# Conditioned LSTM, residual RNN, gated GELU experts and an output LSTM

A Trainium2 kernel in raw Bass, and a series of changes to it. Each change is traced through the code, then its result is given.

The kernel gives each engine its own program, and semaphores make every order between engines. With T = 256 there are four passes of 64 trips and a drain of 32 trips (`body_a`). In each trip of a pass the first LSTM takes one step, the RNN takes the step one 32-step block behind it once there is one, and the experts of block i - 1 are spread over pass i, where the drain counts as pass 4 and has no LSTM step. An expert group goes from TensorE into `up_ps`, then as a biased copy into `u`, through a Square, two GpSimd steps and a Tanh in `inner`, into `hid`, and by a second product into `down_ps`, which is evacuated into `y`. After the drain the gate is computed in `bulk` and `gs`, and a second LSTM runs while the remaining expert blocks finish.

## The inputs

The reference program's inputs, by name, type and shape:

~~~text
x: float32 [8, 256, 256]
cond_1024: float32 [8, 256]
L0_cond_Wx: float32 [256, 1024]
L0_cond_Wh: float32 [256, 1024]
L0_cond_b: float32 [1024]
L1_cond_Wx: float32 [256, 256]
L1_cond_Wh: float32 [256, 256]
L1_cond_b: float32 [256]
L2_cond_gate_w: float32 [768, 4]
L2_cond_gate_b: float32 [4]
L2_cond_time_w: float32 [256, 8]
L2_cond_time_b: float32 [8]
L2_cond_ew1: float32 [4, 256, 1024]
L2_cond_eb1: float32 [4, 1024]
L2_cond_ew2: float32 [4, 1024, 256]
L2_cond_eb2: float32 [4, 256]
L2_cond_sw1: float32 [256, 1024]
L2_cond_sb1: float32 [1024]
L2_cond_sw2: float32 [1024, 256]
L2_cond_sb2: float32 [256]
L3_cond_Wx: float32 [256, 1024]
L3_cond_Wh: float32 [256, 1024]
L3_cond_b: float32 [1024]
~~~

## The kernel

This version passes the check below. Parts that the changes do not touch are left out, as marked.

~~~python
from contextlib import ExitStack
import concourse.bass as bass
from concourse import mybir
F32 = mybir.dt.float32
F16 = mybir.dt.float16
I32 = mybir.dt.int32
ALU = mybir.AluOpType
ACT = mybir.ActivationFunctionType
AX_X = mybir.AxisListType.X
P = 128
HALVES = 2
GATES = 4
PARTS = 2
GATE_COLUMN = (3, 1, 0, 2)
CANDIDATE = 3
BLOCK = 32
PASS = 2 * BLOCK
GROUP = 2
SPREAD = 44
PRODUCTS_SLOT = 8
TANH_SCALE = 0.7978845608028654
CUBIC = 0.044715
H_SCALE = 256.0
W_TOP = 2.0 ** 14
def cond_residual_kernel(nc, x, cond_1024, L0_Wx, L0_Wh, L0_b, L1_Wx, L1_Wh, L1_b, gate_w, gate_b, time_w, time_b,
                         ew1, eb1, ew2, eb2, sw1, sb1, sw2, sb2, L3_Wx, L3_Wh, L3_b, out):
    B, T, D = x.shape
    E, _, H = ew1.shape
    assert D == HALVES * P and B == 8 and T % PASS == 0 and L0_Wh.shape == (D, GATES * D)
    PASSES = T // PASS
    BLOCKS = T // BLOCK
    TOK = BLOCK * B
    COLS = HALVES * B
    NE = E + 1
    TILES = H // P
    GPE = TILES // GROUP
    GROUPS = NE * GPE
    THIRD = T // 3
    SPANS = ((0, THIRD), (THIRD, 2 * THIRD), (2 * THIRD, T))
    FILLS = HALVES * GATES // 2
    BANK = 2 * TOK
    assert BANK == 512 and GROUP * TOK == BANK and HALVES * TOK == BANK
    XTILES = TOK // P
    LAG = 3
# ... lines 45 to 50 left out
    MM_PER_ITEM = GROUP * HALVES
    MMS = len(items) * MM_PER_ITEM
# ... lines 53 to 63 left out
        def matmuls(self, w):
            return [n for n in range(MMS) if n * self.width // MMS == w]
    SLOW, FAST, MIDDLE = Window(PASS), Window(BLOCK), Window(SPREAD)
    ROWS = {}
# ... lines 68 to 72 left out
    NROWS = at
    with ExitStack() as ctx:
        def sb(name, shape, dt=F32):
            return ctx.enter_context(nc.sbuf_tensor(name, shape, dt))
        def psum(name):
            return ctx.enter_context(nc.psum_tensor(name, [P, 512], F32))
        def sem(name):
            return ctx.enter_context(nc.semaphore(name))
# ... lines 81 to 148 left out
        y_dram = nc.dram_tensor("expert_out", [BLOCKS, 1 + NE, P, BANK], F32, kind="Internal").ap()
# ... lines 150 to 167 left out
        down_done, y_evac, y_masked, y_shared = sem("down_done"), sem("y_evac"), sem("y_masked"), sem("y_shared")
        g_dve, g_act, g_pe, g_chain, g_shifted = (
            sem(n) for n in ("gate_dve", "gate_act", "gate_pe", "gate_chain", "gate_shifted"))
        wb_ready = sem("wb_ready")
        y_loaded = sem("y_loaded")
        x2_part, x2_sum = sem("x2_part"), sem("x2_sum")
        x3_ready, out_ps, out_ready, stored = sem("x3_ready"), sem("out_ps"), sem("out_ready"), sem("stored")
        block = ctx.enter_context(nc.Block())
        def column(name, n=0):
            return vec[:, ROWS[name] + n:ROWS[name] + n + 1]
        def columns(name, n, start=0):
            return vec[:, ROWS[name] + start:ROWS[name] + start + n]
        def cond_T():
            return columns("cond", COLS).rearrange("p (b h) -> p h b", h=HALVES)
        LAID = 8
        Z_COLS = GATES * PARTS * B
        assert LAID * Z_COLS == 512 and BLOCK % LAID == 0
        def z_of(slot, m):
            first = slot % LAID * Z_COLS
            return z_banks[m][:, first:first + Z_COLS].rearrange("p (g a b) -> p g a b", a=PARTS, b=B)
        def lstm_at(i):
            return not (isinstance(i, int) and i == PASSES)
        def rnn_at(i, s):
            if isinstance(i, int) and not 0 <= PASS * i + s - BLOCK < T:
                return None
            t = s - BLOCK
            return t % BLOCK, (t // BLOCK) % 2, i * PASS + t, 2 * i + t // BLOCK
        def experts_a(i, s):
            if isinstance(i, int) and i == 0:
                return None
            if isinstance(i, int) and i == PASSES:
                return FAST, s, PASSES - 1
            return SLOW, s, i - 1
        FIRST_H3 = 20
        def experts_b(s):
            c = PASSES + s // SPREAD
            return (MIDDLE, s % SPREAD, c) if c < BLOCKS else None
        LOAD_SLOT = 24
        assert all(SPREAD * (c - PASSES + 1) < BLOCK * (c - 2) + LOAD_SLOT for c in range(PASSES, BLOCKS))
        def combine(ops, on, n, parity, k):
# ... lines 208 to 219 left out
            base = y_back[E].rearrange(flat) if k == 1 else acc
            ops.tensor_tensor(acc, base, part[:].rearrange(flat), ALU.add).then_inc(x2_sum, 1)
        @block.sync
        def _(sp):
            def at(v):
                return v if isinstance(v, int) else sp.snap(v)
            def load_x(n):
                t, taken = at(n % BLOCKS * BLOCK), at(n)
                if not isinstance(n, int) or n > 0:
                    sp.wait_ge(xT_ps, taken)
                for j in range(XTILES):
                    half = B // XTILES
                    sp.dma_start(x_rows[:, j, :], x[half * j:half * (j + 1), bass.ds(t, BLOCK), :]
                                 ).then_inc(x_in, 16)
# ... lines 234 to 252 left out
            for e in range(NE):
# ... lines 254 to 256 left out
                sp.dma_start(down_w[:, e], w2.rearrange("(j p) n -> p j n", p=P)).then_inc(expert_dma[e], 16)
            sp.dma_start(gate_w_sb[:], gate_w.rearrange("(k p) n -> p k n", p=P)).then_inc(gate_params_in, 16)
            sp.dma_start(time_w_sb[:], time_w.rearrange("(k p) n -> p k n", p=P)).then_inc(gate_params_in, 16)
            sp.dma_start(gate_b_sb[:], gate_b.rearrange("(a n) -> a n", a=1)).then_inc(gate_params_in, 16)
            sp.dma_start(time_b_sb[:], time_b.rearrange("(a n) -> a n", a=1)).then_inc(gate_params_in, 16)
            sp.wait_ge(wh_split, 1)
            sp.wait_ge(h0_z, 1)
            sp.dma_start(wh[:], L3_Wh.rearrange("(k p) n -> p k n", p=P)).then_inc(wh_in, 16)
            def store_experts(win, w, c):
                for e in range(NE):
                    if w == win.out[e]:
# ... lines 268 to 277 left out
            def body_a(i):
                for s in range(PASS if lstm_at(i) else BLOCK):
                    if lstm_at(i) and s % BLOCK == 0:
                        load_x(2 * i + s // BLOCK + 1)
                    if experts_a(i, s) is not None:
                        store_experts(*experts_a(i, s))
            body_a(0)
            with sp.Fori(1, PASSES) as i:
                body_a(i)
            sp.wait_ge(xz_ps, FILLS * (BLOCKS + 1))
            sp.dma_start(wx[:], L3_Wx.rearrange("(k p) n -> p k n", p=P)).then_inc(wx_in, 16)
            body_a(PASSES)
            def load_block(n):
                if n > 0:
                    sp.wait_ge(x2_sum, E * n)
                for e in range(NE):
                    sp.wait_ge(expert_dma[e], 32 + 16 * (n + 1))
                for e in range(NE):
                    sp.dma_start(y_back[e].rearrange("p t h b -> p (t h b)"), y_dram[n, 1 + e]).then_inc(y_loaded, 16)
            def store(n):
                t = n * BLOCK
                sp.wait_ge(out_ready, n + 1)
                half = B // XTILES
                for j in range(XTILES):
                    sp.dma_start(out[half * j:half * (j + 1), t:t + BLOCK, :],
                                 out_rows[:, j, :]).then_inc(stored, 16)
# ... lines 304 to 319 left out
        def _(pe):
            def mm(out_ap, lhsT, rhs, start, stop):
                return nc.tensor.matmul(out_ap, lhsT, rhs, start=start, stop=stop, skip_group_check=True)
            def tb(ap):
                return ap.rearrange("p (t b) -> p t b", b=B)
            def gate_column(gate, m):
                return GATE_COLUMN[gate] * D + m * P
            def transposes(n):
                pe.wait_ge(x_in, 16 * XTILES * (n + 1))
                for k in range(HALVES):
                    for j in range(XTILES):
                        last = nc.tensor.transpose(bulk[0][:, (XTILES * k + j) * P:(XTILES * k + j + 1) * P],
                                                   x_rows[:, j, k * P:(k + 1) * P], ident[:])
                last.then_inc(xT_ps, 1)
            def x_product(fill, r, rhs):
                j, k = r // HALVES, r % HALVES
                m, gate = fill // 2, 2 * (fill % 2) + j
                c = gate_column(gate, m)
                last = mm(tb(bulk[fill % 2][:, j * TOK:(j + 1) * TOK]), wx[:, k, c:c + P], rhs[:, :, k, :],
                          k == 0, k == HALVES - 1)
                if r == 2 * HALVES - 1:
                    last.then_inc(xz_ps, 1)
            def lay_xz(parity, slot, lstm, steps):
                if not (isinstance(steps, int) and steps == 0):
                    pe.wait_ge(zs_ready, HALVES * steps)
                for m in range(HALVES):
                    out_z = z_banks[m][:].rearrange("p (n a b) -> p n a b", a=PARTS, b=B)[:, :, 0]
                    mm(out_z, ident_z[:, lstm], xz[:, parity, m, slot:slot + LAID].rearrange("p t g b -> p (t g) b"),
                       True, False)
# ... lines 349 to 360 left out
            def first_h(bank, n):
                c = gate_column(n % GATES, n // GATES)
                for k in range(HALVES):
                    last = mm(bank[:, n * B:(n + 1) * B], wh[:, k, c:c + P], cond_T()[:, k], k == 0, k == 1)
                if n == GATES * HALVES - 1:
                    last.then_inc(h0_z, 1)
            def rnn_step(slot, parity, done, c):
                if slot == 0:
                    pe.wait_ge(rnn_x_ready, c + 1)
                    for m in range(HALVES):
                        for k in range(HALVES):
                            last = mm(tb(bulk[1][:, m * TOK:(m + 1) * TOK]), wx1[:, k, m * P:(m + 1) * P],
                                      rnn_x[:, parity, :, k, :], k == 0, k == 1)
                    last.then_inc(rnn_xz_ps, 1)
                pe.wait_ge(rnn_h_ready, done + 1)
                for k in range(HALVES):
                    for m in range(HALVES):
                        for a in range(PARTS):
                            last = mm(z1[:, m * PARTS * B:(m + 1) * PARTS * B], wh1_16[:, a, k, m * P:(m + 1) * P],
                                      rnn_h16[:, k].rearrange("p a b -> p (a b)"), k == m == a == 0, k == a == 1)
                last.then_inc(rnn_z_ready, 1)
            def expert_products(win, w, c):
                for n in win.matmuls(w):
                    kind, q = items[n // MM_PER_ITEM]
                    r = n % MM_PER_ITEM
                    e, g = q // GPE, q % GPE
                    if kind == "up":
                        if r == 0 and q == 0:
                            pe.wait_ge(x1_ready, c + 1)
                        if r == 0 and q >= 2:
                            pe.wait_ge(u_ready, GROUPS * c + q - 1)
                        j, k = r // HALVES, r % HALVES
                        last = mm(tb(up_ps[q % 2][:, j * TOK:(j + 1) * TOK]),
                                  up_w[:, e, k, (GROUP * g + j) * P:(GROUP * g + j + 1) * P],
                                  x1[:, bass.ds(c * BLOCK, BLOCK), k, :], k == 0, k == 1)
                        if r == MM_PER_ITEM - 1:
                            last.then_inc(up_done, 1)
                    else:
                        if r == 0:
                            pe.wait_ge(hid_ready, GROUPS * c + q + 1)
                            if g == 0 and e > 0:
                                pe.wait_ge(y_evac, 2 * (NE * c + e))
# ... lines 403 to 410 left out
            pe.wait_ge(consts, 2)
            nc.tensor.transpose(up_ps[0][:, 0:NROWS], rows[0:NROWS, :], ident[0:NROWS, 0:NROWS]).then_inc(vec_ps, 1)
            transposes(0)
            pe.wait_ge(vec_ready, 1)
# ... lines 415 to 419 left out
            for fill in range(FILLS):
                if fill >= 2:
                    pe.wait_ge(xz_ready, fill - 1)
                for r in range(2 * HALVES):
                    x_product(fill, r, xT[:, 0])
# ... lines 425 to 434 left out
            def next_products(n, slot, rhs, with_rnn):
                fill, r = divmod(slot - PRODUCTS_SLOT, 5)
                if 0 <= fill < FILLS and r < 4:
                    if r == 0:
                        if fill == 1 and with_rnn is not None:
                            pe.wait_ge(rnn_xz_ready, with_rnn + 1)
                        if fill >= 2:
                            pe.wait_ge(xz_ready, FILLS * n + fill - 1)
                    x_product(fill, r, rhs)
            def body_a(i):
                for s in range(PASS if lstm_at(i) else BLOCK):
                    slot, parity = s % BLOCK, s // BLOCK
                    if lstm_at(i):
                        lstm_step(PASS * i + s, 1, slot)
                    if isinstance(i, int) and i == 0 and 0 <= s - FIRST_H3 < GATES * HALVES:
                        if s == FIRST_H3:
                            pe.wait_ge(wh_in, 32)
                        first_h(up_ps[0], s - FIRST_H3)
                    if slot == 0:
                        pe.wait_ge(xz_ready, FILLS * (2 * i + parity + 1))
                    r = rnn_at(i, s)
                    if r is not None:
                        rnn_step(*r)
                    if lstm_at(i):
                        n = 2 * i + parity + 1
                        if slot == 2:
                            transposes(n)
                        if slot == PRODUCTS_SLOT:
                            pe.wait_ge(xT_ready, n + 1)
                        next_products(n, slot, xT[:, 1 - parity], None if r is None else r[3])
                    if experts_a(i, s) is not None:
                        expert_products(*experts_a(i, s))
                    if lstm_at(i):
                        if slot == BLOCK - 1:
                            pe.wait_ge(xz_ready, FILLS * (n + 1))
                            lay_xz(1 - parity, 0, 0, PASS * i + s + 1)
                        elif slot % LAID == LAID - 1:
                            lay_xz(parity, slot + 1, 0, PASS * i + s + 1)
            body_a(0)
            for e in range(NE):
                pe.wait_ge(expert_dma[e], 32)
            pe.wait_ge(h0_added, 2)
            with pe.Fori(1, PASSES) as i:
                body_a(i)
            body_a(PASSES)
            pe.wait_ge(gate_params_in, 64)
            pe.wait_ge(rnn_xz_ready, BLOCKS)
            pe.wait_ge(g_dve, 1)
            for n in range(3 * HALVES):
                mm(bulk[0][0:B, 0:E], gate_in[:, n // HALVES, n % HALVES, :], gate_w_sb[:, n, :], n == 0, False)
            mm(bulk[0][0:B, 0:E], ones[0:1, 0:B], gate_b_sb[0:1, :], False, True)
            for n in range(HALVES):
                mm(bulk[1][0:B, 0:2 * E], silu[:, n * B:(n + 1) * B], time_w_sb[:, n, :], n == 0, False)
            mm(bulk[1][0:B, 0:2 * E], ones[0:1, 0:B], time_b_sb[0:1, :], False, True).then_inc(g_pe, 1)
            pe.wait_ge(g_dve, 2)
            mm(bulk[0][:, 0:E * B], ones[0:B, :], spread[:].rearrange("p e b -> p (e b)"), True, True).then_inc(g_pe, 1)
            XB = BLOCKS + 1
            pe.wait_ge(wx_in, 32)
            pe.wait_ge(x2_sum, E)
            for fill in range(FILLS):
                if fill >= 2:
                    pe.wait_ge(xz_ready, FILLS * XB + fill - 1)
                for r in range(2 * HALVES):
                    x_product(fill, r, x2[:, 0])
# ... lines 499 to 510 left out
            for s in range(T):
# ... lines 512 to 514 left out
                if slot == 0:
                    pe.wait_ge(xz_ready, FILLS * (XB + n + 1))
                if slot == 1 and n > 0:
                    out_transposes(n - 1)
# ... lines 519 to 528 left out
                elif slot == BLOCK - 1 and not last_block:
                    pe.wait_ge(xz_ready, FILLS * (XB + n + 2))
                    lay_xz(1 - parity, 0, 1, T + s + 1)
            out_transposes(BLOCKS - 1)
        @block.scalar
        def _(act):
            def lstm_gates(step, n):
                for m in range(HALVES):
                    act.wait_ge(zs_ready, HALVES * step + m + 1)
                    nc.scalar.activation(cell[:, m, 1:1 + GATES].rearrange("p g b -> p (g b)"),
                                         zs[:, m].rearrange("p g b -> p (g b)"), ACT.Tanh,
                                         scale=unscale[:, n:n + 1]).then_inc(gates_ready, 1)
            def lstm_cell(step):
                for m in range(HALVES):
                    act.wait_ge(cell_ready, HALVES * step + m + 1)
                    nc.scalar.activation(tanh_c[:, m], cell[:, m, 0], ACT.Tanh, scale=0.5).then_inc(cell_tanh, 1)
            def rnn_step(slot, parity, done, c):
                if slot == BLOCK // 2 and not (isinstance(c, int) and c == 0):
                    act.wait_ge(x1_ready, c)
                act.wait_ge(rnn_zs_ready, done + 1)
                nc.scalar.activation(rnn_h[:, parity, slot], rnn_zs[:], ACT.Tanh).then_inc(rnn_tanh, 1)
            def expert_steps(win, w, c):
                for q in range(GROUPS):
                    if w == win.tanh[q]:
                        act.wait_ge(poly_done, GROUPS * c + q + 1)
                        nc.scalar.activation(inner[:, q % 2], inner[:, q % 2], ACT.Tanh,
                                             scale=TANH_SCALE).then_inc(th_done, 1)
                for e in range(NE):
                    if w == win.out[e]:
                        act.wait_ge(down_done, NE * c + e + 1)
                        act.wait_ge(expert_dma[e], 32 + 16 * c)
                        for m in range(HALVES):
                            bias = column("eb2", HALVES * e + m) if e < E else column("sb2", m)
                            nc.scalar.activation(y[:, e, :, m, :],
                                                 down_ps[:, m * TOK:(m + 1) * TOK].rearrange("p (t b) -> p t b", b=B),
                                                 ACT.Identity, bias=bias, scale=0.5).then_inc(y_evac, 1)
                for q in range(GROUPS):
                    if w == win.up[q]:
                        act.wait_ge(up_done, GROUPS * c + q + 1)
                        if q >= 4:
                            act.wait_ge(hid_ready, GROUPS * c + q - 3)
                        e, g = q // GPE, q % GPE
                        for j in range(GROUP):
                            bias = column("eb1", e * TILES + g * GROUP + j) if e < E else column("sb1", g * GROUP + j)
                            last = nc.scalar.activation(u[:, q % 4, j * TOK:(j + 1) * TOK],
                                                        up_ps[q % 2][:, j * TOK:(j + 1) * TOK], ACT.Identity, bias=bias)
                        last.then_inc(u_ready, 1)
                        act.wait_ge(u_ready, GROUPS * c + q + 1)
                        if q >= 2:
                            act.wait_ge(hid_ready, GROUPS * c + q - 1)
                        nc.scalar.activation(inner[:, q % 2], u[:, q % 4], ACT.Square,
                                             scale=CUBIC ** 0.5).then_inc(sq_ready, 1)
            act.wait_ge(vec_ready, 1)
            nc.scalar.activation(silu[:], columns("cond", COLS), ACT.Sigmoid).then_inc(g_act, 1)
            def body_a(i):
                for s in range(PASS if lstm_at(i) else BLOCK):
                    if lstm_at(i):
                        lstm_gates(PASS * i + s, 0)
                    r = rnn_at(i, s)
                    if r is not None:
                        rnn_step(*r)
                    if lstm_at(i):
                        lstm_cell(PASS * i + s)
                    if experts_a(i, s) is not None:
                        expert_steps(*experts_a(i, s))
# ... lines 594 to 596 left out
            body_a(PASSES)
            act.wait_ge(g_shifted, 1)
            nc.scalar.activation(gs[:, 12:16], gs[:, 8:12], ACT.Exp).then_inc(g_act, 1)
            for s in range(T):
# ... lines 601 to 605 left out
        def _(dve):
            chained = [0]
            def then(ins):
                chained[0] += 1
                ins.then_inc(g_chain, 1)
                dve.wait_ge(g_chain, chained[0])
            def find_max(n, w):
                nc.vector.tensor_reduce(w_max[:, n:n + 1], w[:].rearrange("p k n -> p (k n)"), AX_X, ALU.max,
                                        apply_absolute_value=True).then_inc(w_max_ready, 1)
            def find_scale(n):
                one = slice(n, n + 1)
# ... lines 617 to 627 left out
            def weight_parts(n):
                if n == 1:
                    return ((up_scale, slice(0, D)),)
                g_at = CANDIDATE * D
                return ((up_half, slice(0, g_at)), (up_scale, slice(g_at, g_at + D)))
            def split_high(n, w, w16):
                one = slice(n, n + 1)
                for factor, cols in weight_parts(n):
                    last = nc.vector.tensor_scalar(w16[:, 0, :, cols], w[:, :, cols], factor[:, one], None, ALU.mult)
                return last
            def split_low(n, w, w16, done):
                one = slice(n, n + 1)
                for factor, cols in weight_parts(n):
                    last = nc.vector.scalar_tensor_tensor(w16[:, 1, :, cols], w[:, :, cols], factor[:, one],
                                                          w16[:, 0, :, cols], ALU.mult, ALU.subtract)
                last.then_inc(done, 1)
            def split_weights(n, w, w16, done):
                find_scale(n)
                then(split_high(n, w, w16))
                split_low(n, w, w16, done)
            def start_lstm():
                nc.vector.memset(cell[:, :, 0], 0.0)
                nc.vector.memset(h16[:], 0.0).then_inc(h_ready, HALVES)
            def add_first_h(product):
                first = xz[:, 0, :, 0]
                product = product.rearrange("p (h g b) -> p h g b", h=HALVES, g=GATES)
                nc.vector.tensor_tensor(first[:, :, 0], first[:, :, 0], product[:, :, 0], ALU.add)
                nc.vector.scalar_tensor_tensor(
                    first[:, :, 1:GATES].rearrange("p h g b -> p h (g b)"),
                    product[:, :, 1:GATES].rearrange("p h g b -> p h (g b)"), 0.5,
                    first[:, :, 1:GATES].rearrange("p h g b -> p h (g b)"), ALU.mult, ALU.add).then_inc(h0_added, 1)
            def z_sum(step, slot, m):
                dve.wait_ge(z_ready, HALVES * step + m + 1)
                nc.vector.reduce_sum(zs[:, m], z_of(slot, m).rearrange("p g a b -> p g b a"), AX_X).then_inc(zs_ready, 1)
            def gate_products(step, m):
                dve.wait_ge(gates_ready, HALVES * step + m + 1)
                nc.vector.scalar_tensor_tensor(prod[:, m], cell[:, m, 2:4], 1.0, cell[:, m, 0:2], ALU.add,
                                               ALU.mult).then_inc(prod_ready, 1)
            def new_cell(step, m):
                dve.wait_ge(prod_ready, HALVES * step + m + 1)
                nc.vector.scalar_tensor_tensor(cell[:, m, 0], prod[:, m, 0], 0.5, prod[:, m, 1], ALU.mult,
                                               ALU.add).then_inc(cell_ready, 1)
            def output_gate(m):
                nc.vector.tensor_scalar(o_scaled[:, m], cell[:, m, GATES], 1.0, H_SCALE / 2, ALU.add,
                                        ALU.mult).then_inc(o_ready, 1)
            def h_high(step, slot, m):
                dve.wait_ge(cell_tanh, HALVES * step + m + 1)
                dve.wait_ge(o_ready, HALVES * step + m + 1)
                nc.vector.tensor_tensor(h_seq[:, slot, m], o_scaled[:, m], tanh_c[:, m], ALU.mult).then_inc(h_parts, 1)
                nc.vector.tensor_tensor(h16[:, m, 0], o_scaled[:, m], tanh_c[:, m], ALU.mult).then_inc(h_parts, 1)
            def h_low(step, slot, m):
                dve.wait_ge(h_parts, PARTS * (HALVES * step + m + 1))
                nc.vector.tensor_tensor(h16[:, m, 1], h_seq[:, slot, m], h16[:, m, 0], ALU.subtract).then_inc(h_ready, 1)
            def lstm_step(step, slot, rnn):
# ... lines 682 to 700 left out
                h_low(step, slot, 1)
            def rnn_z(slot, parity, done, c):
                if slot == 0:
                    dve.wait_ge(rnn_xz_ps, c + 1)
# ... lines 705 to 714 left out
                zp = z1[:, 0:COLS * PARTS].rearrange("p (n a b) -> p n a b", a=PARTS, b=B)
                dve.wait_ge(rnn_z_ready, done + 2)
                nc.vector.scalar_tensor_tensor(rnn_zt[:], zp[:, :, 1], unscale[:, 1:2], rnn_xz[:, slot], ALU.mult,
                                               ALU.add).then_inc(rnn_zt_ready, 1)
            def rnn_sum(slot, parity, done, c):
                zp = z1[:, 0:COLS * PARTS].rearrange("p (n a b) -> p n a b", a=PARTS, b=B)
                dve.wait_ge(rnn_zt_ready, done + 1)
                nc.vector.scalar_tensor_tensor(rnn_zs[:], zp[:, :, 0], unscale[:, 1:2], rnn_zt[:], ALU.mult,
                                               ALU.add).then_inc(rnn_zs_ready, 1)
            def rnn_high(slot, parity, done, c):
                dve.wait_ge(rnn_tanh, done + 1)
                nc.vector.tensor_scalar(rnn_h16[:, :, 0], rnn_h[:, parity, slot], H_SCALE, None,
                                        ALU.mult).then_inc(rnn_h1_ready, 1)
            def rnn_low(slot, parity, done, c):
                dve.wait_ge(rnn_h1_ready, done + 1)
                nc.vector.scalar_tensor_tensor(rnn_h16[:, :, 1], rnn_h[:, parity, slot], H_SCALE, rnn_h16[:, :, 0],
                                               ALU.mult, ALU.subtract).then_inc(rnn_h_ready, 1)
            def take_xT(n, parity):
                dve.wait_ge(xT_ps, n + 1)
                for k in range(HALVES):
                    last = nc.vector.tensor_copy(
                        xT[:, parity, :, k, :].rearrange("p t b -> p b t"),
                        bulk[0][:, k * TOK:(k + 1) * TOK].rearrange("p (b t) -> p b t", t=BLOCK))
                last.then_inc(xT_ready, 1)
            def take_xz(n, fill, parity, bias, gates=(0, 1)):
                m, gate = fill // 2, 2 * (fill % 2)
                if 0 in gates:
                    dve.wait_ge(xz_ps, FILLS * n + fill + 1)
                for j in gates:
                    half = (None, ALU.add) if gate + j == 0 else (0.5, ALU.add, ALU.mult)
                    last = nc.vector.tensor_scalar(
                        xz[:, parity, m, :, gate + j, :],
                        bulk[fill % 2][:, j * TOK:(j + 1) * TOK].rearrange("p (t b) -> p t b", b=B),
                        column(bias, GATES * m + gate + j), *half)
                if 1 in gates:
                    last.then_inc(xz_ready, 1)
            def next_products(n, slot, parity, bias):
                for gate in range(2):
                    fill, r = divmod(slot - PRODUCTS_SLOT - 4 - gate, 5)
                    if 0 <= fill < FILLS and r == 0:
                        take_xz(n, fill, parity, bias, (gate,))
            def expert_steps(win, w, c):
                for q in range(GROUPS):
                    if w == win.hid[q]:
                        dve.wait_ge(th_done, GROUPS * c + q + 1)
                        nc.vector.scalar_tensor_tensor(hid[:, q % 4], inner[:, q % 2], 1.0, u[:, q % 4],
                                                       ALU.add, ALU.mult).then_inc(hid_ready, 1)
            dve.wait_ge(wh_in, 16)
            find_max(0, wh)
            dve.wait_ge(vec_ps, 1)
            nc.vector.tensor_copy(vec[:, 0:NROWS], up_ps[0][:, 0:NROWS]).then_inc(vec_ready, 1)
            take_xT(0, 0)
            dve.wait_ge(w1_in, 32)
            find_max(1, wh1)
            split_weights(0, wh, wh16, wh_split)
            dve.wait_ge(vec_ready, 1)
            for fill in range(FILLS):
                take_xz(0, fill, 0, "L0_b")
            dve.wait_ge(h0_z, 1)
            dve.wait_ge(xz_ready, FILLS)
            add_first_h(down_ps[:, 0:GATES * COLS])
            start_lstm()
# ... lines 777 to 780 left out
            def sum_span(n):
                a, b_ = SPANS[n]
                return nc.vector.reduce_sum(sums[:, n].rearrange("p h b -> p (h b)"),
                                            x1[:, a:b_].rearrange("p t h b -> p (h b) t"), AX_X)
            def in_drain(s):
# ... lines 786 to 792 left out
                elif s in (10, 13):
                    assert SPANS[1][1] <= T - BLOCK
                    dve.wait_ge(x1_ready, BLOCKS - 1)
                    sum_span((s - 10) // 3)
            def body_a(i):
                for s in range(PASS if lstm_at(i) else BLOCK):
                    slot, parity = s % BLOCK, s // BLOCK
                    step = PASS * i + s
                    r = rnn_at(i, s)
                    if lstm_at(i):
                        lstm_step(step, slot, r)
                    elif r is not None:
                        for part_ in (rnn_z, rnn_sum, rnn_high, rnn_low):
                            part_(*r)
                    if lstm_at(i):
                        n = 2 * i + parity + 1
                        if isinstance(i, int) and i == 0 and s == FIRST_H3 + GATES * HALVES:
                            dve.wait_ge(h0_z, 2)
                            nc.vector.tensor_copy(first_h3[:], up_ps[0][:, 0:GATES * COLS]).then_inc(h0_added, 1)
                            dve.wait_ge(wh_in, 32)
                            find_max(2, wh)
                        if slot == 3:
                            take_xT(n, 1 - parity)
                        next_products(n, slot, 1 - parity, "L0_b")
                        if slot == BLOCK - 1:
                            dve.wait_ge(h_parts, PARTS * HALVES * (step + 1))
                            flat = "p t h b -> p (t h b)"
                            nc.vector.scalar_tensor_tensor(rnn_x[:, parity].rearrange(flat), h_seq[:].rearrange(flat),
                                                           1 / H_SCALE, xT[:, parity].rearrange(flat), ALU.mult,
                                                           ALU.add).then_inc(rnn_x_ready, 1)
                    if experts_a(i, s) is not None:
                        expert_steps(*experts_a(i, s))
                    if not lstm_at(i):
                        in_drain(s)
            body_a(0)
            with dve.Fori(1, PASSES) as i:
                body_a(i)
            body_a(PASSES)
            dve.wait_ge(x1_ready, BLOCKS)
            then(sum_span(2))
            head, wrist, proprio = (sums[:, n] for n in range(3))
            lengths = [b_ - a for a, b_ in SPANS]
            then(nc.vector.tensor_tensor(gate_in[:, 1], head, proprio, ALU.add))
# ... lines 836 to 838 left out
            then(nc.vector.tensor_scalar(gate_in[:, 1], gate_in[:, 1], 1.0 / (lengths[0] + lengths[2]), None, ALU.mult))
            then(nc.vector.tensor_scalar(gate_in[:, 2], gate_in[:, 2], 1.0 / (lengths[1] + lengths[2]), None, ALU.mult))
            dve.wait_ge(g_act, 1)
            then(nc.vector.tensor_tensor(gtmp[:], silu[:], columns("cond", COLS), ALU.mult))
            nc.vector.tensor_copy(silu[:].rearrange("p (h b) -> p h b", h=HALVES),
                                  gtmp[:].rearrange("p (b h) -> p h b", h=HALVES)).then_inc(g_dve, 1)
            dve.wait_ge(g_pe, 1)
            mod, logits, shifted, expd = gs[:, 0:8], gs[:, 16:20], gs[:, 8:12], gs[:, 12:16]
            score, rank, top, wgt = gs[:, 20:24], gs[:, 24:28], gs[:, 28:32], gs[:, 32:36]
            one = gs[:, 40:41]
            then(nc.vector.tensor_copy(mod, bulk[1][0:B, 0:2 * E]))
            then(nc.vector.tensor_scalar(mod[:, 0:E], mod[:, 0:E], 1.0, None, ALU.add))
            then(nc.vector.tensor_tensor(logits, bulk[0][0:B, 0:E], mod[:, 0:E], ALU.mult))
            then(nc.vector.tensor_tensor(logits, logits, mod[:, E:2 * E], ALU.add))
            then(nc.vector.reduce_max(one, logits, AX_X))
            nc.vector.tensor_scalar(shifted, logits, one, None, ALU.subtract).then_inc(g_shifted, 1)
            dve.wait_ge(g_act, 2)
            then(nc.vector.reduce_sum(gs[:, 41:42], expd, AX_X))
            then(nc.vector.reciprocal(gs[:, 42:43], gs[:, 41:42]))
            then(nc.vector.tensor_scalar(score, expd, gs[:, 42:43], None, ALU.mult))
            then(nc.vector.memset(rank, 0.0))
            for j in range(E):
                s_j = score[:, j:j + 1]
                if j > 0:
                    then(nc.vector.scalar_tensor_tensor(rank[:, 0:j], score[:, 0:j], s_j, rank[:, 0:j],
# ... lines 864 to 872 left out
            nc.vector.tensor_tensor(spread[:], wgt[:, :, None].to_broadcast([B, E, B]),
                                    ident[0:B, None, 0:B].to_broadcast([B, E, B]), ALU.mult).then_inc(g_dve, 1)
            dve.wait_ge(g_pe, 2)
            nc.vector.tensor_copy(wb[:].rearrange("p e b -> p (e b)"), bulk[0][:, 0:E * B]).then_inc(wb_ready, 1)
            dve.wait_ge(wb_ready, 1)
            for k in range(1, NE):
                combine(nc.vector, dve, 0, 0, k)
            XB = BLOCKS + 1
            for fill in range(FILLS):
                take_xz(XB, fill, 0, "L3_b")
            dve.wait_ge(xz_ready, FILLS * (XB + 1))
            dve.wait_ge(h0_added, 2)
            add_first_h(first_h3[:])
            start_lstm()
            def take_out(n):
                dve.wait_ge(out_ps, n + 1)
                if n > 0:
                    dve.wait_ge(stored, 16 * XTILES * n)
                nc.vector.tensor_copy(out_rows[:].rearrange("p j d -> p (j d)"), bulk[0][:]).then_inc(out_ready, 1)
            for s in range(T):
                n, slot = divmod(s, BLOCK)
# ... lines 894 to 910 left out
        def _(pool):
            nc.gpsimd.memset(ident[:], 0.0).then_inc(pool_c, 1)
            nc.gpsimd.memset(ones[:], 1.0).then_inc(consts, 1)
            pool.wait_ge(pool_c, 1)
            nc.gpsimd.affine_select(out=ident[:], in_=ident[:], compare_op=ALU.not_equal, fill=1.0, base=0,
                                    pattern=[[-1, P]], channel_multiplier=1).then_inc(consts, 1)
            nc.gpsimd.memset(keep[:], 1.0).then_inc(pool_c, 1)
            pool.wait_ge(pool_c, 2)
            nc.gpsimd.memset(keep[:, 0, THIRD:2 * THIRD], 0.0).then_inc(pool_c, 1)
            nc.gpsimd.memset(keep[:, 1, 0:THIRD], 0.0).then_inc(pool_c, 1)
            pool.wait_ge(pool_c, 4)
            def spread_max(n):
                pool.wait_ge(w_max_ready, n + 1)
                nc.gpsimd.partition_all_reduce(w_top[:, n:n + 1], w_max[:, n:n + 1], P,
                                               bass.bass_isa.ReduceOp.max).then_inc(w_top_ready, 1)
            spread_max(0)
            spread_max(1)
            def expert_steps(win, w, c):
                for q in range(GROUPS):
                    if w == win.square[q]:
                        n = GROUPS * c + q
                        pool.wait_ge(sq_ready, n + 1)
                        v = inner[:, q % 2]
                        nc.gpsimd.tensor_tensor(v, v, u[:, q % 4], ALU.mult).then_inc(pool_chain, 1)
                        pool.wait_ge(pool_chain, n + 1)
                        nc.gpsimd.tensor_tensor(v, v, u[:, q % 4], ALU.add).then_inc(poly_done, 1)
                for e in (1, 2, E):
                    if w == win.out[e]:
                        pool.wait_ge(y_evac, 2 * (NE * c + e + 1))
                        if e < E:
                            mask = keep[:, e - 1, bass.ds(c * BLOCK, BLOCK)]
                            nc.gpsimd.tensor_tensor(
                                y[:, e].rearrange("p t h b -> p t (h b)"), y[:, e].rearrange("p t h b -> p t (h b)"),
                                mask[:, :, None].to_broadcast([P, BLOCK, COLS]), ALU.mult).then_inc(y_masked, 1)
                        else:
                            nc.gpsimd.tensor_tensor(
                                y[:, e].rearrange("p t h b -> p (t h b)"), y[:, e].rearrange("p t h b -> p (t h b)"),
                                x1[:, bass.ds(c * BLOCK, BLOCK)].rearrange("p t h b -> p (t h b)"),
                                ALU.add).then_inc(y_shared, 1)
            def body_a(i):
                for s in range(PASS if lstm_at(i) else BLOCK):
                    r = rnn_at(i, s)
                    if r is not None and r[0] == BLOCK - 1:
                        _, parity, done, c = r
                        pool.wait_ge(rnn_tanh, done + 1)
                        nc.gpsimd.tensor_tensor(x1[:, bass.ds(c * BLOCK, BLOCK)].rearrange("p t h b -> p (t h b)"),
                                                rnn_x[:, parity].rearrange("p t h b -> p (t h b)"),
                                                rnn_h[:, parity].rearrange("p t h b -> p (t h b)"),
                                                ALU.add).then_inc(x1_ready, 1)
                    if experts_a(i, s) is not None:
                        expert_steps(*experts_a(i, s))
            spread_max(2)
            body_a(0)
            with pool.Fori(1, PASSES) as i:
                body_a(i)
            body_a(PASSES)
            pool.wait_ge(wb_ready, 1)
            for s in range(T):
                n, slot = divmod(s, BLOCK)
                if slot in (1, 3, 5, 7) and n < BLOCKS - 1:
                    combine(nc.gpsimd, pool, n + 1, (n + 1) % 2, (slot + 1) // 2)
                if experts_b(s) is not None:
                    expert_steps(*experts_b(s))
_INS = ["x", "cond_1024", "L0_cond_Wx", "L0_cond_Wh", "L0_cond_b", "L1_cond_Wx", "L1_cond_Wh", "L1_cond_b",
# ... lines 975 to 977 left out
def kernel(**inputs):
# ... lines 979 to 984 left out
    for name in _INS:
        a = _np.ascontiguousarray(inputs[name])
        arrays[f"in_{name}_dram"] = a
        args.append(nc.dram_tensor(f"in_{name}_dram", a.shape, _mybir.dt.from_np(a.dtype), kind="ExternalInput").ap())
    out = nc.dram_tensor("out_dram", (8, 256, 256), _mybir.dt.float32, kind="ExternalOutput").ap()
# ... lines 990 to 993 left out
~~~

## The check

Each version is built for the chip and then run in the instruction-level simulator with its race detector on. The run must end, and the outputs must be finite and agree with the reference within bounds. A version can fail by a data race (a PSUM bank conflict among them), a semaphore race, a deadlock, NaN or inf, wrong values, a read of memory that it has not written, or a refusal by the build. The simulator fills memory that was never written with NaN and refuses most reads of bytes that still belong to an earlier tile.

## Change 1, to the kernel above

~~~diff
--- before.py
+++ after.py
@@ -543,8 +543,6 @@
                     act.wait_ge(cell_ready, HALVES * step + m + 1)
                     nc.scalar.activation(tanh_c[:, m], cell[:, m, 0], ACT.Tanh, scale=0.5).then_inc(cell_tanh, 1)
             def rnn_step(slot, parity, done, c):
-                if slot == BLOCK // 2 and not (isinstance(c, int) and c == 0):
-                    act.wait_ge(x1_ready, c)
                 act.wait_ge(rnn_zs_ready, done + 1)
                 nc.scalar.activation(rnn_h[:, parity, slot], rnn_zs[:], ACT.Tanh).then_inc(rnn_tanh, 1)
             def expert_steps(win, w, c):
~~~

The change removes the Scalar engine's wait on `x1_ready` at the middle slot of each block after block 0 in its `rnn_step`. Two things are to be checked: whether every write to `rnn_h[:, parity, slot]` still comes after GpSimd's `x1` add has read that half two blocks earlier, and whether the Vector engine's rewrite of `rnn_x[:, parity]` still comes after the same add.

GpSimd's queue holds the `x1` add of block 2i - 1 in trip 31 of pass i and that of block 2i in trip 63, each ahead of that trip's `expert_steps`. A group's steps there end in `.then_inc(poly_done, 1)`. By the Trainium skill's GPSIMD Engine Reference, each core starts an instruction after its share of the one before, and completion needs all eight. A `poly_done` count therefore proves every add queued earlier, and `act.wait_ge(poly_done, GROUPS * c + q + 1)` precedes the Tanh of each expert group. The `rnn_h` half that an add reads is rewritten from 33 trips later. `matmuls` spreads a block's products evenly over 64 trips, so groups pass in each such gap, and the writes follow the add.

The Vector engine rewrites an `rnn_x` half at slot 31, again 32 trips after its add. In between, its `hid` steps wait for `th_done`, which the Tanh raises after `poly_done`. Blocks 0 and 1 fill fresh halves; the first rewrite is block 2's in pass 1, where experts already run. Both orders stand without the removed wait.

Verdict: it passes the check.

Result: the version passed the check.

## Change 2, on top of change 1

~~~diff
--- before.py
+++ after.py
@@ -177,6 +177,8 @@
             return vec[:, ROWS[name] + n:ROWS[name] + n + 1]
         def columns(name, n, start=0):
             return vec[:, ROWS[name] + start:ROWS[name] + start + n]
+        def bias_over(name, n, start):
+            return columns(name, n, start)[:, :, None].to_broadcast([P, n, TOK])
         def cond_T():
             return columns("cond", COLS).rearrange("p (b h) -> p h b", h=HALVES)
         LAID = 8
@@ -734,29 +736,35 @@
                         xT[:, parity, :, k, :].rearrange("p t b -> p b t"),
                         bulk[0][:, k * TOK:(k + 1) * TOK].rearrange("p (b t) -> p b t", t=BLOCK))
                 last.then_inc(xT_ready, 1)
-            def take_xz(n, fill, parity, bias, gates=(0, 1)):
+            def take_xz(n, fill, parity, bias):
                 m, gate = fill // 2, 2 * (fill % 2)
-                if 0 in gates:
-                    dve.wait_ge(xz_ps, FILLS * n + fill + 1)
-                for j in gates:
+                dve.wait_ge(xz_ps, FILLS * n + fill + 1)
+                for j in range(2):
                     half = (None, ALU.add) if gate + j == 0 else (0.5, ALU.add, ALU.mult)
                     last = nc.vector.tensor_scalar(
                         xz[:, parity, m, :, gate + j, :],
                         bulk[fill % 2][:, j * TOK:(j + 1) * TOK].rearrange("p (t b) -> p t b", b=B),
                         column(bias, GATES * m + gate + j), *half)
-                if 1 in gates:
-                    last.then_inc(xz_ready, 1)
+                last.then_inc(xz_ready, 1)
             def next_products(n, slot, parity, bias):
-                for gate in range(2):
-                    fill, r = divmod(slot - PRODUCTS_SLOT - 4 - gate, 5)
-                    if 0 <= fill < FILLS and r == 0:
-                        take_xz(n, fill, parity, bias, (gate,))
+                fill, r = divmod(slot - PRODUCTS_SLOT, 5)
+                if 0 <= fill < FILLS and r == 4:
+                    take_xz(n, fill, parity, bias)
             def expert_steps(win, w, c):
                 for q in range(GROUPS):
                     if w == win.hid[q]:
                         dve.wait_ge(th_done, GROUPS * c + q + 1)
                         nc.vector.scalar_tensor_tensor(hid[:, q % 4], inner[:, q % 2], 1.0, u[:, q % 4],
                                                        ALU.add, ALU.mult).then_inc(hid_ready, 1)
+                for q in range(GROUPS):
+                    if w == win.up[q]:
+                        dve.wait_ge(up_done, GROUPS * c + q + 1)
+                        e, g = q // GPE, q % GPE
+                        bias = bias_over("eb1", GROUP, e * TILES + g * GROUP) if e < E else \
+                            bias_over("sb1", GROUP, g * GROUP)
+                        nc.vector.tensor_tensor(u[:, q % 4].rearrange("p (j n) -> p j n", j=GROUP),
+                                                up_ps[q % 2][:].rearrange("p (j n) -> p j n", j=GROUP),
+                                                bias, ALU.add).then_inc(u_ready, 1)
             dve.wait_ge(wh_in, 16)
             find_max(0, wh)
             dve.wait_ge(vec_ps, 1)
@@ -818,6 +826,13 @@
                             nc.vector.scalar_tensor_tensor(rnn_x[:, parity].rearrange(flat), h_seq[:].rearrange(flat),
                                                            1 / H_SCALE, xT[:, parity].rearrange(flat), ALU.mult,
                                                            ALU.add).then_inc(rnn_x_ready, 1)
+                    if r is not None and r[0] == BLOCK - 1:
+                        _, rparity, done, c = r
+                        dve.wait_ge(rnn_tanh, done + 1)
+                        nc.vector.tensor_tensor(x1[:, bass.ds(c * BLOCK, BLOCK)].rearrange("p t h b -> p (t h b)"),
+                                                rnn_x[:, rparity].rearrange("p t h b -> p (t h b)"),
+                                                rnn_h[:, rparity].rearrange("p t h b -> p (t h b)"),
+                                                ALU.add).then_inc(x1_ready, 1)
                     if experts_a(i, s) is not None:
                         expert_steps(*experts_a(i, s))
                     if not lstm_at(i):
@@ -947,14 +962,6 @@
                                 ALU.add).then_inc(y_shared, 1)
             def body_a(i):
                 for s in range(PASS if lstm_at(i) else BLOCK):
-                    r = rnn_at(i, s)
-                    if r is not None and r[0] == BLOCK - 1:
-                        _, parity, done, c = r
-                        pool.wait_ge(rnn_tanh, done + 1)
-                        nc.gpsimd.tensor_tensor(x1[:, bass.ds(c * BLOCK, BLOCK)].rearrange("p t h b -> p (t h b)"),
-                                                rnn_x[:, parity].rearrange("p t h b -> p (t h b)"),
-                                                rnn_h[:, parity].rearrange("p t h b -> p (t h b)"),
-                                                ALU.add).then_inc(x1_ready, 1)
                     if experts_a(i, s) is not None:
                         expert_steps(*experts_a(i, s))
             spread_max(2)
~~~

The change has the Vector engine add the up bias into `u`, moves the `x1` add there from GpSimd, and evacuates both gates of a fill in one `take_xz` call. Two things are to be checked: whether the `x1` add reads `rnn_x` and `rnn_h` before either is overwritten, and whether each group of `u` has one writer and one increment of `u_ready`.

The Vector engine issues the `x1` add in the trip with `r[0] == BLOCK - 1`, behind `dve.wait_ge(rnn_tanh, done + 1)`. It reads half `rparity`, while the `rnn_x` write of that trip goes to the other half, because the RNN runs one block behind. While the LSTM runs, the next write to the half it reads stands 32 trips later in the same queue, behind a wait for that trip's `h_parts` counts, which Vector instructions later than the add raise. The Scalar engine rewrites `rnn_h` only behind `rnn_zs_ready` from a later Vector instruction. This place holds.

For `u`, the diff adds a copy at `win.up[q]` on the Vector engine and leaves the Scalar engine's copy at the same slot. For q below 4 both wait only for `up_done >= GROUPS * c + q + 1`. At c = 0, q = 0 both are released by count 1, and both read `up_ps[0]`, one whole bank of 512 fp32. Neither waits for the other. The Trainium skill's PSUM page forbids two engines on one bank and quadrant together, reads included.

The same instructions also both write `u[:, 0]`, and `u_ready` rises by 2 per group. Each instruction reads the bank before it writes its own result, so the unordered reads of `up_ps[0]` are met first.

Verdict: it fails with a data race.

Result: the version failed with a data race.

~~~text
PsumBankConflict: PSUM bank conflict (core 0): DVE READ(up0) and the earlier Activation READ(up0) both use PSUM bank 3, partitions 0-31, and nothing orders them: the earlier instruction is Activation instruction #301 and engine DVE is only synchronized with Activation instructions through #299. Two engines may not access one 2048-byte PSUM bank within the same 32-partition quadrant at the same time, reads included and whether or not their bytes overlap (here partitions 0-127 on Activation and 0-127 on DVE): the bank is one single-ported RAM per partition and the hardware does not arbitrate. On trn2 the NEFF runs to completion and NRT reports TRAINIUM_NC_ERROR_TYPE_PSUM_COLLISION (NRT_EXEC_COMPLETED_WITH_ERR, code 1004), a colliding read can return corrupted data and a colliding Activation or DVE write is mostly dropped; measured for every pairing of a PE write, an Activation read or write and a DVE read or write in one block, clean across quadrants and across banks. Order the two with a semaphore wait, or put them on different banks. (neuron-cc's scheduler fences such pairs, in a pass concourse does not run; Tile serializes the accesses to each PSUM bank.)
[cut]
~~~

## Change 3, on top of change 1

~~~diff
--- before.py
+++ after.py
@@ -177,6 +177,8 @@
             return vec[:, ROWS[name] + n:ROWS[name] + n + 1]
         def columns(name, n, start=0):
             return vec[:, ROWS[name] + start:ROWS[name] + start + n]
+        def bias_over(name, n, start):
+            return columns(name, n, start)[:, :, None].to_broadcast([P, n, TOK])
         def cond_T():
             return columns("cond", COLS).rearrange("p (b h) -> p h b", h=HALVES)
         LAID = 8
@@ -561,16 +563,7 @@
                                                  down_ps[:, m * TOK:(m + 1) * TOK].rearrange("p (t b) -> p t b", b=B),
                                                  ACT.Identity, bias=bias, scale=0.5).then_inc(y_evac, 1)
                 for q in range(GROUPS):
-                    if w == win.up[q]:
-                        act.wait_ge(up_done, GROUPS * c + q + 1)
-                        if q >= 4:
-                            act.wait_ge(hid_ready, GROUPS * c + q - 3)
-                        e, g = q // GPE, q % GPE
-                        for j in range(GROUP):
-                            bias = column("eb1", e * TILES + g * GROUP + j) if e < E else column("sb1", g * GROUP + j)
-                            last = nc.scalar.activation(u[:, q % 4, j * TOK:(j + 1) * TOK],
-                                                        up_ps[q % 2][:, j * TOK:(j + 1) * TOK], ACT.Identity, bias=bias)
-                        last.then_inc(u_ready, 1)
+                    if w == win.square[q]:
                         act.wait_ge(u_ready, GROUPS * c + q + 1)
                         if q >= 2:
                             act.wait_ge(hid_ready, GROUPS * c + q - 1)
@@ -734,29 +727,35 @@
                         xT[:, parity, :, k, :].rearrange("p t b -> p b t"),
                         bulk[0][:, k * TOK:(k + 1) * TOK].rearrange("p (b t) -> p b t", t=BLOCK))
                 last.then_inc(xT_ready, 1)
-            def take_xz(n, fill, parity, bias, gates=(0, 1)):
+            def take_xz(n, fill, parity, bias):
                 m, gate = fill // 2, 2 * (fill % 2)
-                if 0 in gates:
-                    dve.wait_ge(xz_ps, FILLS * n + fill + 1)
-                for j in gates:
+                dve.wait_ge(xz_ps, FILLS * n + fill + 1)
+                for j in range(2):
                     half = (None, ALU.add) if gate + j == 0 else (0.5, ALU.add, ALU.mult)
                     last = nc.vector.tensor_scalar(
                         xz[:, parity, m, :, gate + j, :],
                         bulk[fill % 2][:, j * TOK:(j + 1) * TOK].rearrange("p (t b) -> p t b", b=B),
                         column(bias, GATES * m + gate + j), *half)
-                if 1 in gates:
-                    last.then_inc(xz_ready, 1)
+                last.then_inc(xz_ready, 1)
             def next_products(n, slot, parity, bias):
-                for gate in range(2):
-                    fill, r = divmod(slot - PRODUCTS_SLOT - 4 - gate, 5)
-                    if 0 <= fill < FILLS and r == 0:
-                        take_xz(n, fill, parity, bias, (gate,))
+                fill, r = divmod(slot - PRODUCTS_SLOT, 5)
+                if 0 <= fill < FILLS and r == 4:
+                    take_xz(n, fill, parity, bias)
             def expert_steps(win, w, c):
                 for q in range(GROUPS):
                     if w == win.hid[q]:
                         dve.wait_ge(th_done, GROUPS * c + q + 1)
                         nc.vector.scalar_tensor_tensor(hid[:, q % 4], inner[:, q % 2], 1.0, u[:, q % 4],
                                                        ALU.add, ALU.mult).then_inc(hid_ready, 1)
+                for q in range(GROUPS):
+                    if w == win.up[q]:
+                        dve.wait_ge(up_done, GROUPS * c + q + 1)
+                        e, g = q // GPE, q % GPE
+                        bias = bias_over("eb1", GROUP, e * TILES + g * GROUP) if e < E else \
+                            bias_over("sb1", GROUP, g * GROUP)
+                        nc.vector.tensor_tensor(u[:, q % 4].rearrange("p (j n) -> p j n", j=GROUP),
+                                                up_ps[q % 2][:].rearrange("p (j n) -> p j n", j=GROUP),
+                                                bias, ALU.add).then_inc(u_ready, 1)
             dve.wait_ge(wh_in, 16)
             find_max(0, wh)
             dve.wait_ge(vec_ps, 1)
@@ -818,6 +817,13 @@
                             nc.vector.scalar_tensor_tensor(rnn_x[:, parity].rearrange(flat), h_seq[:].rearrange(flat),
                                                            1 / H_SCALE, xT[:, parity].rearrange(flat), ALU.mult,
                                                            ALU.add).then_inc(rnn_x_ready, 1)
+                    if r is not None and r[0] == BLOCK - 1:
+                        _, rparity, done, c = r
+                        dve.wait_ge(rnn_tanh, done + 1)
+                        nc.vector.tensor_tensor(x1[:, bass.ds(c * BLOCK, BLOCK)].rearrange("p t h b -> p (t h b)"),
+                                                rnn_x[:, rparity].rearrange("p t h b -> p (t h b)"),
+                                                rnn_h[:, rparity].rearrange("p t h b -> p (t h b)"),
+                                                ALU.add).then_inc(x1_ready, 1)
                     if experts_a(i, s) is not None:
                         expert_steps(*experts_a(i, s))
                     if not lstm_at(i):
~~~

The change moves the biased copy into `u` from the Scalar to the Vector engine, issues the Square at `win.square`, merges the `take_xz` halves, and adds an `x1` add on the Vector engine. Two things are to be checked: whether `x1_ready` rises exactly once per block of `x1`, and whether `u[:, q % 4]` is rewritten only after all readers of its earlier group.

The new add on the Vector engine runs when `r[0] == BLOCK - 1`, waits for `rnn_tanh >= done + 1`, writes block c of `x1` and raises `x1_ready`. GpSimd's `body_a` still holds an add with the same condition, wait, output and increment. The first case is pass 0, s = 63: t = 31, c = 0, done = 31, so one `rnn_tanh` count of 32 releases both engines. Neither waits for the other, and both write the same 512 columns of `x1`. The writes are unordered.

Both adds form the same sum, but the count is spoiled as well. `x1_ready` rises twice per block, so TensorE's `pe.wait_ge(x1_ready, c + 1)` for block 1 asks for 2, which block 0 alone supplies. That fault needs a later wait; the double write of block 0 comes first.

For `u`, `experts_a` returns None at i = 0, so no quarter of `u` is written before pass 1. There the copy has one writer, the Vector engine, and groups 0 to 3 of the first block take fresh quarters. The unordered writes to `x1` stand earlier, at the end of pass 0.

Verdict: it fails with a data race.

Result: the version failed with a data race.

~~~text
RaceCondition: Single-core race (core 0)
WRITE(x1) without proper synchronization with prior op WRITE(x1) which is Pool instruction #17, but this WRITE is only synchronized with Pool instructions through #14.
Prior Instruction I-34609 :  PL TensorTensor wait:S[rnn_tanh]>=32 out=[dt.float32@x1_set:[[4096, 128], [1, 512]]] in=[dt.float32@rnn_x_set:[[1024, 128], [1, 512]], dt.float32@rnn_h_set:[[1024, 128], [1, 512]]] op=AluOpType.add  update:S[x1_ready]++1
Current Instruction I-23780 : DVE TensorTensor wait:S[rnn_tanh]>=32 out=[dt.float32@x1_set:[[4096, 128], [1, 512]]] in=[dt.float32@rnn_x_set:[[1024, 128], [1, 512]], dt.float32@rnn_h_set:[[1024, 128], [1, 512]]] op=AluOpType.add  update:S[x1_ready]++1
~~~

## Change 4, on top of change 1

~~~diff
--- before.py
+++ after.py
@@ -177,6 +177,8 @@
             return vec[:, ROWS[name] + n:ROWS[name] + n + 1]
         def columns(name, n, start=0):
             return vec[:, ROWS[name] + start:ROWS[name] + start + n]
+        def bias_over(name, n, start):
+            return columns(name, n, start)[:, :, None].to_broadcast([P, n, TOK])
         def cond_T():
             return columns("cond", COLS).rearrange("p (b h) -> p h b", h=HALVES)
         LAID = 8
@@ -561,16 +563,7 @@
                                                  down_ps[:, m * TOK:(m + 1) * TOK].rearrange("p (t b) -> p t b", b=B),
                                                  ACT.Identity, bias=bias, scale=0.5).then_inc(y_evac, 1)
                 for q in range(GROUPS):
-                    if w == win.up[q]:
-                        act.wait_ge(up_done, GROUPS * c + q + 1)
-                        if q >= 4:
-                            act.wait_ge(hid_ready, GROUPS * c + q - 3)
-                        e, g = q // GPE, q % GPE
-                        for j in range(GROUP):
-                            bias = column("eb1", e * TILES + g * GROUP + j) if e < E else column("sb1", g * GROUP + j)
-                            last = nc.scalar.activation(u[:, q % 4, j * TOK:(j + 1) * TOK],
-                                                        up_ps[q % 2][:, j * TOK:(j + 1) * TOK], ACT.Identity, bias=bias)
-                        last.then_inc(u_ready, 1)
+                    if w == win.square[q]:
                         act.wait_ge(u_ready, GROUPS * c + q + 1)
                         if q >= 2:
                             act.wait_ge(hid_ready, GROUPS * c + q - 1)
@@ -734,29 +727,35 @@
                         xT[:, parity, :, k, :].rearrange("p t b -> p b t"),
                         bulk[0][:, k * TOK:(k + 1) * TOK].rearrange("p (b t) -> p b t", t=BLOCK))
                 last.then_inc(xT_ready, 1)
-            def take_xz(n, fill, parity, bias, gates=(0, 1)):
+            def take_xz(n, fill, parity, bias):
                 m, gate = fill // 2, 2 * (fill % 2)
-                if 0 in gates:
-                    dve.wait_ge(xz_ps, FILLS * n + fill + 1)
-                for j in gates:
+                dve.wait_ge(xz_ps, FILLS * n + fill + 1)
+                for j in range(2):
                     half = (None, ALU.add) if gate + j == 0 else (0.5, ALU.add, ALU.mult)
                     last = nc.vector.tensor_scalar(
                         xz[:, parity, m, :, gate + j, :],
                         bulk[fill % 2][:, j * TOK:(j + 1) * TOK].rearrange("p (t b) -> p t b", b=B),
                         column(bias, GATES * m + gate + j), *half)
-                if 1 in gates:
-                    last.then_inc(xz_ready, 1)
+                last.then_inc(xz_ready, 1)
             def next_products(n, slot, parity, bias):
-                for gate in range(2):
-                    fill, r = divmod(slot - PRODUCTS_SLOT - 4 - gate, 5)
-                    if 0 <= fill < FILLS and r == 0:
-                        take_xz(n, fill, parity, bias, (gate,))
+                fill, r = divmod(slot - PRODUCTS_SLOT, 5)
+                if 0 <= fill < FILLS and r == 4:
+                    take_xz(n, fill, parity, bias)
             def expert_steps(win, w, c):
                 for q in range(GROUPS):
                     if w == win.hid[q]:
                         dve.wait_ge(th_done, GROUPS * c + q + 1)
                         nc.vector.scalar_tensor_tensor(hid[:, q % 4], inner[:, q % 2], 1.0, u[:, q % 4],
                                                        ALU.add, ALU.mult).then_inc(hid_ready, 1)
+                for q in range(GROUPS):
+                    if w == win.up[q]:
+                        dve.wait_ge(up_done, GROUPS * c + q + 1)
+                        e, g = q // GPE, q % GPE
+                        bias = bias_over("eb1", GROUP, e * TILES + g * GROUP) if e < E else \
+                            bias_over("sb1", GROUP, g * GROUP)
+                        nc.vector.tensor_tensor(u[:, q % 4].rearrange("p (j n) -> p j n", j=GROUP),
+                                                up_ps[q % 2][:].rearrange("p (j n) -> p j n", j=GROUP),
+                                                bias, ALU.add).then_inc(u_ready, 1)
             dve.wait_ge(wh_in, 16)
             find_max(0, wh)
             dve.wait_ge(vec_ps, 1)
@@ -818,6 +817,13 @@
                             nc.vector.scalar_tensor_tensor(rnn_x[:, parity].rearrange(flat), h_seq[:].rearrange(flat),
                                                            1 / H_SCALE, xT[:, parity].rearrange(flat), ALU.mult,
                                                            ALU.add).then_inc(rnn_x_ready, 1)
+                    if r is not None and r[0] == BLOCK - 1:
+                        _, rparity, done, c = r
+                        dve.wait_ge(rnn_tanh, done + 1)
+                        nc.vector.tensor_tensor(x1[:, bass.ds(c * BLOCK, BLOCK)].rearrange("p t h b -> p (t h b)"),
+                                                rnn_x[:, rparity].rearrange("p t h b -> p (t h b)"),
+                                                rnn_h[:, rparity].rearrange("p t h b -> p (t h b)"),
+                                                ALU.add).then_inc(x1_ready, 1)
                     if experts_a(i, s) is not None:
                         expert_steps(*experts_a(i, s))
                     if not lstm_at(i):
@@ -947,14 +953,6 @@
                                 ALU.add).then_inc(y_shared, 1)
             def body_a(i):
                 for s in range(PASS if lstm_at(i) else BLOCK):
-                    r = rnn_at(i, s)
-                    if r is not None and r[0] == BLOCK - 1:
-                        _, parity, done, c = r
-                        pool.wait_ge(rnn_tanh, done + 1)
-                        nc.gpsimd.tensor_tensor(x1[:, bass.ds(c * BLOCK, BLOCK)].rearrange("p t h b -> p (t h b)"),
-                                                rnn_x[:, parity].rearrange("p t h b -> p (t h b)"),
-                                                rnn_h[:, parity].rearrange("p t h b -> p (t h b)"),
-                                                ALU.add).then_inc(x1_ready, 1)
                     if experts_a(i, s) is not None:
                         expert_steps(*experts_a(i, s))
             spread_max(2)
~~~

The change moves the biased copy into `u` and the `x1` add to the Vector engine, issues the Square at `win.square`, and evacuates both gates in one `take_xz` call. Two things are to be checked: whether `u[:, q % 4]` is rewritten only after every reader of group `q - 4` is done, and whether `rnn_x` and `rnn_h` outlive the `x1` add that reads them.

A quarter of `u` is read by the Square, two GpSimd steps and the Vector engine's `hid` step. `hid` waits for `th_done`, the Tanh for `poly_done`, and GpSimd for `sq_ready`, so `hid` comes last. In the kernel above, which passes, the Scalar engine parks at `win.up[q]` on `hid_ready >= GROUPS * c + q - 3`. The Vector engine cannot go through a later trip without that engine's gates or, in the drain, its `rnn_step` Tanh, so `hid` of group q - 4 lies no later than `win.up[q]`. The new `expert_steps` runs its `hid` loop ahead of the copy, and the copy's wait on `up_done` covers `hid` of group q - 4, because TensorE waits for that group's `hid_ready` count before its down product, which it issues ahead of the up product of group q. Groups 0 to 3 follow the whole window of the block before. The rewrite is safe.

In trip 31 the add reads half 1 of `rnn_x` while half 0 is written; in trip 63 the reverse. While the LSTM runs, the half it reads is rewritten 32 trips later in the same queue, behind a wait for that trip's `h_parts` counts, which Vector instructions later than the add raise. `rnn_h` of that half is rewritten from block c + 2, behind `act.wait_ge(rnn_zs_ready, done + 1)`, raised by a `rnn_sum` queued after the add. Both inputs outlive it.

Verdict: it passes the check.

Result: the version passed the check.

## Change 5, on top of change 4

~~~diff
--- before.py
+++ after.py
@@ -852,7 +852,7 @@
             one = gs[:, 40:41]
             then(nc.vector.tensor_copy(mod, bulk[1][0:B, 0:2 * E]))
             then(nc.vector.tensor_scalar(mod[:, 0:E], mod[:, 0:E], 1.0, None, ALU.add))
-            then(nc.vector.tensor_tensor(logits, bulk[0][0:B, 0:E], mod[:, 0:E], ALU.mult))
+            then(nc.vector.tensor_tensor(logits, down_ps[0:B, 0:E], mod[:, 0:E], ALU.mult))
             then(nc.vector.tensor_tensor(logits, logits, mod[:, E:2 * E], ALU.add))
             then(nc.vector.reduce_max(one, logits, AX_X))
             nc.vector.tensor_scalar(shifted, logits, one, None, ALU.subtract).then_inc(g_shifted, 1)
~~~

The change makes the Vector engine's `logits` multiplication take its PSUM operand from `down_ps[0:B, 0:E]` instead of `bulk[0][0:B, 0:E]`. Two things are to be checked: whether `down_ps[0:B, 0:E]` holds the gate products when `g_pe` reaches 1, and whether no TensorE write to the bank of `down_ps` can overlap this read.

The gate matmuls and their bias matmul write `bulk[0][0:B, 0:E]`, and the last time matmul raises `g_pe`. `down_ps` holds the last expert product of block 3. The multiplication therefore takes expert output as logits, which is a wrong value.

TensorE issues its last down product before the gate matmuls, and matmuls complete in program order, so `g_pe >= 1` covers it. Its next waits, `g_dve >= 2` and `x2_sum >= E`, are met only after the logits. No TensorE write overlaps the read.

The Scalar engine also reads this bank. With NE = 5 its evacuation of expert 4, block 3, waits for `down_done >= 20`. The last product, n = MMS - 1, falls in trip 31 of the 32-trip drain, and the two evacuating reads follow that trip's `rnn_step` Tanh. That Tanh is the last the Vector engine knows of: `g_act >= 1` is the early Sigmoid, and `g_act >= 2` comes after `g_shifted`, behind the logits. The Vector read of partitions 0 to 7 and the Scalar read of columns 256 to 511 share one bank and quadrant with no order. This race is met before any output is compared.

Verdict: it fails with a data race.

Result: the version failed with a data race.

~~~text
PsumBankConflict: PSUM bank conflict (core 0): DVE READ(down) and the earlier Activation READ(down) both use PSUM bank 5, partitions 0-31, and nothing orders them: the earlier instruction is Activation instruction #1481 and engine DVE is only synchronized with Activation instructions through #1479. Two engines may not access one 2048-byte PSUM bank within the same 32-partition quadrant at the same time, reads included and whether or not their bytes overlap (here partitions 0-127 on Activation and 0-7 on DVE): the bank is one single-ported RAM per partition and the hardware does not arbitrate. On trn2 the NEFF runs to completion and NRT reports TRAINIUM_NC_ERROR_TYPE_PSUM_COLLISION (NRT_EXEC_COMPLETED_WITH_ERR, code 1004), a colliding read can return corrupted data and a colliding Activation or DVE write is mostly dropped; measured for every pairing of a PE write, an Activation read or write and a DVE read or write in one block, clean across quadrants and across banks. Order the two with a semaphore wait, or put them on different banks. (neuron-cc's scheduler fences such pairs, in a pass concourse does not run; Tile serializes the accesses to each PSUM bank.)
[cut]
~~~

## Change 6, on top of change 4

~~~diff
--- before.py
+++ after.py
@@ -483,8 +483,8 @@
             pe.wait_ge(rnn_xz_ready, BLOCKS)
             pe.wait_ge(g_dve, 1)
             for n in range(3 * HALVES):
-                mm(bulk[0][0:B, 0:E], gate_in[:, n // HALVES, n % HALVES, :], gate_w_sb[:, n, :], n == 0, False)
-            mm(bulk[0][0:B, 0:E], ones[0:1, 0:B], gate_b_sb[0:1, :], False, True)
+                mm(down_ps[0:B, 0:E], gate_in[:, n // HALVES, n % HALVES, :], gate_w_sb[:, n, :], n == 0, False)
+            mm(down_ps[0:B, 0:E], ones[0:1, 0:B], gate_b_sb[0:1, :], False, True)
             for n in range(HALVES):
                 mm(bulk[1][0:B, 0:2 * E], silu[:, n * B:(n + 1) * B], time_w_sb[:, n, :], n == 0, False)
             mm(bulk[1][0:B, 0:2 * E], ones[0:1, 0:B], time_b_sb[0:1, :], False, True).then_inc(g_pe, 1)
~~~

The change makes the gate matmuls and their bias matmul on TensorE write `down_ps[0:B, 0:E]` instead of `bulk[0][0:B, 0:E]`. Two things are to be checked: whether the Scalar engine has finished reading the last expert's output from `down_ps` before these matmuls start, and whether the Vector engine's `logits` multiplication reads the PSUM region that they write.

The Scalar engine empties `down_ps` in two reads per expert, columns 0 to 255 and 256 to 511, each raising `y_evac`. For expert 4 of block 3 they wait for `down_done >= 20`. The last product, n = MMS - 1, falls in trip 31 of the 32-trip drain, and the reads follow that trip's `rnn_step` Tanh. TensorE's expert waits precede that product, so none can cover these reads. Then it waits for `gate_params_in >= 64`, `rnn_xz_ready >= 8` and `g_dve >= 1`. The Vector engine gives `g_dve` after `x1_ready >= BLOCKS`, which rests on the RNN's last Tanh, and after `g_act >= 1`, the Sigmoid ahead of all passes. Nothing there follows `y_evac` counts 39 and 40. The first gate matmul writes partitions 0 to 7 of the bank while the last read of it is unordered: two engines on one bank and quadrant.

The `logits` line still multiplies `bulk[0][0:B, 0:E]`, which no longer receives the gate products, so the logits are wrong too. That read comes after `g_pe >= 1`, behind these matmuls, so the conflict on `down_ps` comes first.

Verdict: it fails with a data race.

Result: the version failed with a data race.

~~~text
PsumBankConflict: PSUM bank conflict (core 0): PE WRITE(down) and the earlier Activation READ(down) both use PSUM bank 5, partitions 0-31, and nothing orders them: the earlier instruction is Activation instruction #1481 and engine PE is only synchronized with Activation instructions through #1479. Two engines may not access one 2048-byte PSUM bank within the same 32-partition quadrant at the same time, reads included and whether or not their bytes overlap (here partitions 0-127 on Activation and 0-7 on PE): the bank is one single-ported RAM per partition and the hardware does not arbitrate. On trn2 the NEFF runs to completion and NRT reports TRAINIUM_NC_ERROR_TYPE_PSUM_COLLISION (NRT_EXEC_COMPLETED_WITH_ERR, code 1004), a colliding read can return corrupted data and a colliding Activation or DVE write is mostly dropped; measured for every pairing of a PE write, an Activation read or write and a DVE read or write in one block, clean across quadrants and across banks. Order the two with a semaphore wait, or put them on different banks. (neuron-cc's scheduler fences such pairs, in a pass concourse does not run; Tile serializes the accesses to each PSUM bank.)
[cut]
~~~
